# A change to a kernel

A Trainium2 kernel in Tile for eight cores. Each change is traced through the code before it is run; then its result is given, and at the end why.

## The reference

~~~python
import numpy as np
import jax
import jax.numpy as jnp
def _softmax(x, axis=-1):
    return jax.nn.softmax(x, axis=axis)
def _gelu(x):
    return jax.nn.gelu(x, approximate=True)
def _silu(x):
    return jax.nn.silu(x)
def _sigmoid(x):
    return jax.nn.sigmoid(x)
def _layernorm(x, axis=-1, eps=1e-5):
    m = jnp.mean(x, axis=axis, keepdims=True)
    v = jnp.var(x, axis=axis, keepdims=True)
    return (x - m) / jnp.sqrt(v + eps)
def _scatter_add(tgt, idx, src, axis=0):
    return tgt.at[idx].add(src)
def _segment_sum(src, seg, n):
    return jax.ops.segment_sum(src, seg, n)
kernel_name = 'mk_adj_resnorm_d2_adj_128_e95858'
def setup_float32(seed: int = 0):
    np.random.seed(seed)
    _w = jnp.asarray
    def _rec_inputs():
        import jax
        import jax.numpy as jnp
        _gk = jax.random.key(0)
        x = -0.000929 + 1 * jax.random.normal(jax.random.fold_in(_gk, 1), (3327, 128), jnp.float32)
        _w = (1.0 + jnp.arange(3327, dtype=jnp.float32)) ** -0.5
        _w = _w / _w.mean()
        _pij = jnp.clip(0.00480914 * _w[:, None] * _w[None, :], 0.0, 1.0)
        _a = jax.random.uniform(jax.random.fold_in(_gk, 2), (3327, 3327)) < _pij
        _a = jnp.logical_or(_a, jnp.eye(3327, dtype=bool))
        _af = _a.astype(jnp.float32)
        adj = _af
        return x, adj
    x, adj = _rec_inputs()
    def _L0_gnn_setup():
        import jax, jax.numpy as jnp
        import numpy as np
        N = 8192
        D = 128
        EDGE_P = 0.005
        key = jax.random.key(0)
        kx, ka, kb = jax.random.split(key, 3)
        x = jax.random.normal(kx, (N, D), dtype=jnp.float32)
        adj = (jax.random.uniform(ka, (N, N)) < EDGE_P).astype(jnp.float32)
        adj = jnp.maximum(adj, jnp.eye(N, dtype=jnp.float32))
        beta = jax.random.uniform(kb, (1,), dtype=jnp.float32)
        return {'x': x, 'adj': adj, 'beta': beta}
    _L0_gnn_all = _L0_gnn_setup()
    _L0_gnn_in = {k: v for k, v in _L0_gnn_all.items() if k in ('beta', )}
    del _L0_gnn_all
    def _L1_gnn_setup():
        import jax, jax.numpy as jnp
        import numpy as np
        N = 1024
        D = 128
        H = 8
        key = jax.random.key(0)
        ks = jax.random.split(key, 7)
        s = (D * H) ** (-0.5)
        return {'x': jax.random.normal(ks[0], (N, D), dtype=jnp.float32), 'spatial_encoding': jax.random.normal(ks[1], (N, N), dtype=jnp.float32), 'edge_encoding': jax.random.normal(ks[2], (N, N), dtype=jnp.float32), 'Wq': jax.random.normal(ks[3], (D * H, D), dtype=jnp.float32) * s, 'Wk': jax.random.normal(ks[4], (D * H, D), dtype=jnp.float32) * s, 'Wv': jax.random.normal(ks[5], (D * H, D), dtype=jnp.float32) * s, 'Wo': jax.random.normal(ks[6], (D, D * H), dtype=jnp.float32) * s}
    _L1_gnn_all = _L1_gnn_setup()
    _L1_gnn_in = {k: v for k, v in _L1_gnn_all.items() if k in ('Wq', 'Wk', 'Wv', 'Wo', )}
    del _L1_gnn_all
    return {
        "x": x,
        "adj": adj,
        "L0_gnn_beta": _L0_gnn_in["beta"],
        "L1_gnn_Wq": _L1_gnn_in["Wq"],
        "L1_gnn_Wk": _L1_gnn_in["Wk"],
        "L1_gnn_Wv": _L1_gnn_in["Wv"],
        "L1_gnn_Wo": _L1_gnn_in["Wo"],
    }
def reference_float32(x, adj, L0_gnn_beta, L1_gnn_Wq, L1_gnn_Wk, L1_gnn_Wv, L1_gnn_Wo):
    import jax
    import jax.numpy as jnp
    def _L0_gnn_ref(x, adj, beta):
        import jax, jax.numpy as jnp
        import numpy as np
        N = 8192
        D = 128
        EDGE_P = 0.005
        norm2 = jnp.linalg.norm(x, axis=1, keepdims=True)
        cos = beta[0] * (x @ x.T) / (norm2 @ norm2.T + 1e-07)
        masked = cos + (1.0 - adj) * -1000000000.0
        P = jax.nn.softmax(masked, axis=1)
        return P @ x
    def _L1_gnn_ref(x, spatial_encoding, edge_encoding, Wq, Wk, Wv, Wo):
        import jax, jax.numpy as jnp
        import numpy as np
        N = 1024
        D = 128
        H = 8
        n, d = x.shape
        h = Wq.shape[0] // d
        scale = d ** (-0.5)
        q = (x @ Wq.T).reshape(d, n, h)
        k = (x @ Wk.T).reshape(d, n, h)
        v = (x @ Wv.T).reshape(d, n, h)
        a = jnp.einsum('dnh,dmh->dnm', q, k) * scale
        a = a + spatial_encoding + edge_encoding
        a = jax.nn.softmax(a, axis=2)
        out = jnp.einsum('dnm,dmh->dnh', a, v)
        out = out.reshape(n, h * d)
        return out @ Wo.T
    x = _layernorm(x + _L0_gnn_ref(x, adj, L0_gnn_beta), axis=-1)
    x = _layernorm(x + _L1_gnn_ref(x, adj, adj, L1_gnn_Wq, L1_gnn_Wk, L1_gnn_Wv, L1_gnn_Wo), axis=-1)
    return x
def setup_inputs():
    return {k: jnp.asarray(v).astype(jnp.bfloat16) for k, v in setup_float32(0).items()}
def reference(**inputs):
    out = reference_float32(**{k: v.astype(jnp.float32) for k, v in inputs.items()})
    return jax.tree.map(lambda v: v.astype(jnp.bfloat16), out)
~~~

## The kernel

This version passes the check below. Lines that stand in the diff are not repeated here, as marked.

~~~python
import concourse.bass as bass
import concourse.tile as tile
from concourse import mybir
from concourse.masks import make_identity
from concourse.kernels.custom_comms.mesh import tile_mesh_allgather_device
N = 3327
NP = 3328
D = 128
H = 8
NT = 26
NBK = 8
BW = 416
HG = 4
# ... lines 14 to 37 stand in the diff
    wq, wk, wv, wo = ins["L1_gnn_Wq"], ins["L1_gnn_Wk"], ins["L1_gnn_Wv"], ins["L1_gnn_Wo"]
    out = outs[0]
    pid = nc.partition_id()
    r416 = pid * 416
    row_first = (r416 + 3326) % 3327
# ... lines 43 to 374 stand in the diff
        i0, nr = RT[t]
        p0 = 1 if t == 0 else 0
        g0 = i0 + p0 - 1
        eng = nc.sync if t % 2 == 0 else nc.scalar
# ... lines 379 to 383 stand in the diff
~~~

## The check

Each version is built for the chip and then run in the instruction-level simulator with its race detector on. The run must end, and the outputs must be finite and agree with the reference within bounds. A version can fail by a data race, a semaphore race, a deadlock, NaN or inf, wrong values, a read of memory that it has not written, or a refusal by the build. The simulator fills memory that was never written with NaN and refuses most reads of bytes that still belong to an earlier tile. Tile gives a tile its slot at its first write; tiles of one tag take their slots in the order in which the code first writes them, while other ready work may be reordered; a deadlock over slots is found when the kernel is built.

## Change 1, to the kernel above

~~~diff
--- before.py
+++ after.py
@@ -14,24 +14,18 @@
 GL = 417 * 128
 PAD = 144
 OTL = PAD + 53376
+CH = 416
 GROUPS = [list(range(8))]
 BF = mybir.dt.bfloat16
 F32 = mybir.dt.float32
 ACTF = mybir.ActivationFunctionType
 ALU = mybir.AluOpType
 AX = mybir.AxisListType
+PSUM = bass.MemoryType.PSUM
+LR = 105
 RT = [(0, 104), (104, 104), (208, 104), (312, 105)]
 def input_shard_spec():
     return {}
-def layernorm(nc, pool, h, nr, out, mhalf):
-    st = pool.tile([128, 6], F32, name="ln_st")
-    mv = pool.tile([128, 2], F32, name="ln_mv")
-    rs = pool.tile([128, 1], F32, name="ln_rs")
-    nc.vector.bn_stats(out=st[:nr], in_=h)
-    nc.vector.bn_aggr(out=mv[:nr], in_=st[:nr])
-    nc.gpsimd.tensor_scalar(out=rs[:nr], in0=mv[:nr, 1:2], scalar1=1e-5, scalar2=None, op0=ALU.add)
-    nc.gpsimd.tensor_tensor(out=rs[:nr], in0=rs[:nr], in1=mhalf[:nr], op=ALU.pow)
-    nc.vector.tensor_scalar(out=out, in0=h, scalar1=mv[:nr, 0:1], scalar2=rs[:nr], op0=ALU.subtract, op1=ALU.mult)
 def kernel(tc, ins, outs):
     nc = tc.nc
     x, adj, beta = ins["x"], ins["adj"], ins["L0_gnn_beta"]
@@ -43,332 +37,406 @@
     row_last = (r416 + 415) % 3327
     off = 128 - pid * 16
     qkv_d = [nc.dram_tensor(n, [H, GL], BF) for n in ("q_scr", "k_scr", "v_scr")]
-    ot_d = nc.dram_tensor("o_scr", [H, OTL], BF)
+    ot_d = nc.dram_tensor("o_scr", [H + 1, OTL], F32)
     e_d = nc.dram_tensor("e_scr", [NBK, 128, NT * BW], BF)
-    persist = tc.alloc_tile_pool(name="persist", bufs=1)
+    pools = []
+    def mkpool(name, bufs, **kw):
+        p = tc.alloc_tile_pool(name=name, bufs=bufs, **kw)
+        pools.append(p)
+        return p
+    persist = mkpool("persist", 1)
+    lw = mkpool("lw", 1)
+    epool = mkpool("epool", 2)
+    qk = mkpool("qk", 2)
+    ps_s = mkpool("ps_s", 2, space=PSUM)
+    ps_v = mkpool("ps_v", 1, space=PSUM)
+    pro = tc.alloc_tile_pool(name="pro", bufs=1)
     ident = persist.tile([128, 128], BF, name="ident")
     make_identity(nc, ident[:])
-    sel = persist.tile([128, 4, 32], F32, name="sel")
-    nc.gpsimd.memset(sel[:], 0.0)
-    nc.gpsimd.affine_select(out=sel[:], in_=sel[:], compare_op=ALU.not_equal, fill=1.0, base=-8,
-                            pattern=[[-32, 4], [0, 32]], channel_multiplier=1)
     x1 = persist.tile([128, 4, D], F32, name="x1")
     woT = persist.tile([128, H, D], BF, name="woT")
     fin = persist.tile([128, 4, D], BF, name="fin")
-    zpad = persist.tile([8, PAD], BF, name="zpad")
-    nc.gpsimd.memset(zpad[:], 0.0)
-    nc.gpsimd.dma_start(out=ot_d[:, 0:PAD], in_=zpad[:])
-    nc.gpsimd.dma_start(out=ot_d[:, PAD + 16 * N:OTL], in_=zpad[:])
-    nc.gpsimd.memset(fin[:], 0.0)
     mhalf = persist.tile([128, 1], F32, name="mhalf")
-    nc.gpsimd.memset(mhalf[:], -0.5)
+    eps_l0 = persist.tile([128, 1], F32, name="eps_l0")
+    x_nat = persist.tile([128, NT, D], BF, name="x_nat")
+    xT = persist.tile([128, NP], BF, name="xT")
+    nb = persist.tile([128, NP], F32, name="nb")
+    xl = persist.tile([128, 4, D], BF, name="xl")
+    xlT = persist.tile([128, 4, 128], BF, name="xlT")
+    nl = persist.tile([128, 4], F32, name="nl")
+    beta_bc = persist.tile([128, 1], F32, name="beta_bc")
+    wT = [persist.tile([128, H, 128], BF, name=f"wT{i}") for i in range(3)]
+    bnext = persist.tile([128, D], F32, name="bnext")
+    bsend = persist.tile([128, D], F32, name="bsend")
+    bevery = persist.tile([128, 8, D], F32, name="bevery")
     def load_rows(dst, src, t, eng):
         if t == 0:
             eng.dma_start(out=dst[0:1], in_=src[bass.ds(row_first, 1), :])
-            eng.dma_start(out=dst[1:104], in_=src[bass.ds(r416, 103), :])
+            eng.dma_start(out=dst[1:105], in_=src[bass.ds(r416, 104), :])
         elif t < 3:
-            eng.dma_start(out=dst[0:104], in_=src[bass.ds(r416 + (104 * t - 1), 104), :])
+            eng.dma_start(out=dst[0:105], in_=src[bass.ds(r416 + (104 * t - 1), 105), :])
         else:
             eng.dma_start(out=dst[0:104], in_=src[bass.ds(r416 + 311, 104), :])
             eng.dma_start(out=dst[104:105], in_=src[bass.ds(row_last, 1), :])
-    with tc.tile_pool(name="l0", bufs=1) as l0, tc.tile_pool(name="l0w", bufs=2) as l0w, \
-            tc.psum_pool(name="l0ps", bufs=2) as ps, tc.psum_pool(name="l0pt", bufs=2) as pt:
-        x_nat = l0.tile([128, NT, D], BF, name="x_nat")
-        nc.vector.memset(x_nat[:, NT - 1, :], 0.0)
-        nc.sync.dma_start(out=x_nat[:, 0:25, :], in_=x[0:3200, :].rearrange("(t p) c -> p t c", p=128))
-        nc.sync.dma_start(out=x_nat[0:127, 25, :], in_=x[3200:3327, :])
-        xl = l0.tile([128, 4, D], BF, name="xl")
-        nc.vector.memset(xl[:], 0.0)
-        for t in range(4):
-            load_rows(xl[:, t, :], x, t, nc.sync)
-        beta_sb = l0.tile([1, 1], BF, name="beta_sb")
-        nc.sync.dma_start(out=beta_sb[:], in_=beta[:].unsqueeze(0))
-        adjl = []
-        for t in range(4):
-            a = l0.tile([128, N], BF, name=f"adjl{t}")
-            load_rows(a, adj, t, nc.sync if t % 2 == 0 else nc.gpsimd)
-            adjl.append(a)
-        wn = []
-        for i, w in enumerate((wq, wk, wv)):
-            wt = l0.tile([128, 8, D], BF, name=f"w_nat{i}")
-            nc.gpsimd.dma_start(out=wt[:], in_=w[:, :].rearrange("(b p) c -> p b c", p=128))
-            wn.append(wt)
-        wo_nat = l0.tile([128, 1024], BF, name="wo_nat")
-        nc.gpsimd.dma_start(out=wo_nat[:], in_=wo[:, :])
-        ones_bf = l0.tile([128, 128], BF, name="ones_bf")
-        nc.vector.memset(ones_bf[:], 1.0)
-        xT = l0.tile([128, NP], BF, name="xT")
-        xsq = l0.tile([128, NP], BF, name="xsq")
+    def layernorm(h, nr, o):
+        st = lw.tile([128, 6], F32, name="ln_st")
+        mv = lw.tile([128, 2], F32, name="ln_mv")
+        rs = lw.tile([128, 1], F32, name="ln_rs")
+        nc.vector.bn_stats(out=st[:nr], in_=h)
+        nc.vector.bn_aggr(out=mv[:nr], in_=st[:nr])
+        nc.gpsimd.tensor_scalar(out=rs[:nr], in0=mv[:nr, 1:2], scalar1=1e-5, scalar2=None, op0=ALU.add)
+        nc.gpsimd.tensor_tensor(out=rs[:nr], in0=rs[:nr], in1=mhalf[:nr], op=ALU.pow)
+        nc.vector.tensor_scalar(out=o, in0=h, scalar1=mv[:nr, 0:1], scalar2=rs[:nr], op0=ALU.subtract, op1=ALU.mult)
+    def big(name):
+        return lw.tile([128, NP], BF, name=name, tag="big", bufs=4)
+    nc.vector.memset(x_nat[:, NT - 1, :], 0.0)
+    nc.vector.memset(xl[:], 0.0)
+    nc.sync.dma_start(out=x_nat[:, 0:13, :], in_=x[0:1664, :].rearrange("(t p) c -> p t c", p=128))
+    nc.scalar.dma_start(out=x_nat[:, 13:25, :], in_=x[1664:3200, :].rearrange("(t p) c -> p t c", p=128))
+    nc.sync.dma_start(out=x_nat[0:127, 25, :], in_=x[3200:3327, :])
+    load_rows(xl[:, 0, :], x, 0, nc.sync)
+    adj_l0 = big("adj_l0")
+    load_rows(adj_l0[:, 0:N], adj, 0, nc.scalar)
+    beta_sb = pro.tile([1, 1], BF, name="beta_sb")
+    nc.sync.dma_start(out=beta_sb[:], in_=beta[:].unsqueeze(0))
+    for t in range(1, 4):
+        load_rows(xl[:, t, :], x, t, nc.sync)
+    wn = []
+    for i, w in enumerate((wq, wk, wv)):
+        wt = pro.tile([128, 8, D], BF, name=f"w_nat{i}")
+        nc.sync.dma_start(out=wt[:], in_=w[:, :].rearrange("(b p) c -> p b c", p=128))
+        wn.append(wt)
+    wo_nat = pro.tile([128, 1024], BF, name="wo_nat")
+    nc.sync.dma_start(out=wo_nat[:], in_=wo[:, :])
+    nc.gpsimd.memset(mhalf[:], -0.5)
+    nc.gpsimd.memset(eps_l0[:], 1e-7)
+    nc.gpsimd.memset(fin[:], 0.0)
+    nc.gpsimd.memset(bnext[:], 0.0)
+    nc.gpsimd.memset(bsend[:], 0.0)
+    zpad = pro.tile([H + 1, PAD], F32, name="zpad")
+    nc.gpsimd.memset(zpad[:], 1.0)
+    nc.gpsimd.memset(zpad[0:H], 0.0)
+    nc.gpsimd.dma_start(out=ot_d[:, 0:PAD], in_=zpad[:])
+    nc.gpsimd.dma_start(out=ot_d[:, PAD + 16 * N:OTL], in_=zpad[:])
+    ones_bf = pro.tile([128, 128], BF, name="ones_bf")
+    nc.vector.memset(ones_bf[:], 1.0)
+    def stile(shape, dt):
+        return ps_s.tile(shape, dt, name="s", tag="s")
+    xsq = pro.tile([128, NP], BF, name="xsq")
+    for t0 in range(0, NT, 8):
+        n = min(8, NT - t0)
+        p = stile([128, 8, 128], BF)
+        for k in range(n):
+            nc.tensor.transpose(p[:, k, :], x_nat[:, t0 + k, :], ident[:])
+        src = p[:, 0:n, :].rearrange("p a b -> p (a b)")
+        nc.vector.tensor_copy(out=xT[:, t0 * 128:(t0 + n) * 128], in_=src)
+        nc.vector.tensor_mul(out=xsq[:, t0 * 128:(t0 + n) * 128], in0=xT[:, t0 * 128:(t0 + n) * 128],
+                             in1=xT[:, t0 * 128:(t0 + n) * 128])
+    nl2 = pro.tile([128, 4], F32, name="nl2")
+    sqj = pro.tile([128, 128], F32, name="sqj")
+    for t in range(4):
+        nc.scalar.activation(out=sqj[:], in_=xl[:, t, :], func=ACTF.Square, accum_out=nl2[:, t:t + 1])
+    nc.scalar.activation(out=nl[:], in_=nl2[:], func=ACTF.Sqrt)
+    for c0 in range(0, NP, 1536):
+        w = min(1536, NP - c0)
+        p = stile([128, 3, 512], F32)
+        for k in range(0, w, 512):
+            ww = min(512, w - k)
+            nc.tensor.matmul(p[:, k // 512, 0:ww], ones_bf[:], xsq[:, c0 + k:c0 + k + ww], start=True, stop=True)
+        nc.scalar.activation(out=nb[:, c0:c0 + w], in_=p[:].rearrange("p a b -> p (a b)")[:, 0:w], func=ACTF.Sqrt)
+    p = ps_v.tile([128, 4, 128], BF, name="misc", tag="misc")
+    for t in range(4):
+        nc.tensor.transpose(p[:, t, :], xl[:, t, :], ident[:])
+    nc.vector.tensor_copy(out=xlT[:], in_=p[:])
+    pb = ps_v.tile([128, 1], F32, name="misc", tag="misc")
+    nc.tensor.matmul(pb[:], ones_bf[0:1, :], beta_sb[:], start=True, stop=True)
+    nc.vector.tensor_copy(out=beta_bc[:], in_=pb[:])
+    def l0_mask(cs, adjt, nr, c0, w):
+        md = lw.tile([128, CH], F32, name="madd", bufs=2)
+        nc.gpsimd.tensor_scalar(out=md[:nr, 0:w], in0=adjt[:nr, c0:c0 + w], scalar1=1e9, scalar2=-1e9,
+                                op0=ALU.mult, op1=ALU.add)
+        nc.vector.scalar_tensor_tensor(out=cs[:nr, c0:c0 + w], in0=cs[:nr, c0:c0 + w], scalar=beta_bc[:nr],
+                                       in1=md[:nr, 0:w], op0=ALU.mult, op1=ALU.add)
+    def l0_softmax(st):
+        nr = st["nr"]
+        mx = lw.tile([128, 1], F32, name="mx")
+        nc.vector.tensor_reduce(out=mx[:nr], in_=st["mxs"][:nr], op=ALU.max, axis=AX.X, negate=True)
+        pr = big("pr")
+        nc.gpsimd.memset(pr[:, N:NP], 0.0)
+        sm = lw.tile([128, 1], F32, name="sm")
+        nc.scalar.activation(out=pr[:nr, 0:N], in_=st["cs"][:nr, 0:N], func=ACTF.Exp, bias=mx[:nr], scale=1.0,
+                             accum_out=sm[:nr])
+        st["pr"], st["sm"] = pr, sm
+        st["prT"] = lw.tile([128, NT, 106], BF, name="prT")
+    def l0_tr(st, t0, mk):
+        nr, n = st["nr"], min(8, NT - t0)
+        p = mk([128, 8, 128], BF)
+        for k in range(n):
+            nc.tensor.transpose(p[:, k, :nr], st["pr"][:nr, (t0 + k) * 128:(t0 + k + 1) * 128], ident[:nr, :nr])
+        nc.vector.tensor_copy(out=st["prT"][:, t0:t0 + n, :nr], in_=p[:, 0:n, :nr])
+    def l0_pv(st, t, mk):
+        nr = st["nr"]
+        po = mk([128, 128], F32)
+        for k in range(NT):
+            nc.tensor.matmul(po[:nr], st["prT"][:, k, :nr], x_nat[:, k, :], start=(k == 0), stop=(k == NT - 1))
+        rv = lw.tile([128, 1], F32, name="rv")
+        nc.vector.reciprocal(out=rv[:nr], in_=st["sm"][:nr])
+        hh = lw.tile([128, D], F32, name="hh")
+        nc.vector.scalar_tensor_tensor(out=hh[:nr], in0=po[:nr], scalar=rv[:nr], in1=xl[:nr, t, :],
+                                       op0=ALU.mult, op1=ALU.add)
+        layernorm(hh[:nr], nr, x1[:nr, t, :])
+        x1b = lw.tile([128, D], BF, name="x1b")
+        nc.vector.tensor_copy(out=x1b[:nr], in_=x1[:nr, t, :])
+        st["x1b"] = x1b
+    def l0_x1t(st, mk):
+        nr = st["nr"]
+        p = mk([128, 128], BF)
+        nc.tensor.transpose(p[:, :nr], st["x1b"][:nr], ident[:nr, :nr])
+        st["x1T"] = lw.tile([128, 128], BF, name="x1T")
+        nc.vector.tensor_copy(out=st["x1T"][:, :nr], in_=p[:, :nr])
+    def l0_qkv(st, t, i, k, mk, use_act):
+        nr, i0 = st["nr"], RT[t][0]
+        q0 = 0 if t == 0 else 1
+        p = mk([128, 512], F32)
+        nc.tensor.matmul(p[:nr], st["x1T"][:, :nr], wT[i][:].rearrange("c h m -> c (h m)")[:, k * 512:(k + 1) * 512],
+                         start=True, stop=True)
+        qs = lw.tile([128, 4, 128], BF, name="qs", bufs=4)
+        o = qs[:nr].rearrange("p h m -> p (h m)")
+        if use_act:
+            nc.scalar.copy(out=o, in_=p[:nr])
+        else:
+            nc.vector.tensor_copy(out=o, in_=p[:nr])
+        nc.sync.dma_start(out=qkv_d[i][4 * k:4 * k + 4, (i0 + q0) * 128:(i0 + nr) * 128].rearrange("h (i m) -> i h m", m=128),
+                          in_=qs[q0:nr])
+    def e_part(e, a, nr, s0, skip, t0, mk):
+        n = min(8, NT - t0)
+        p = mk([128, 8, 128], BF)
+        full = n if t0 + n < NT else n - 1
+        for k in range(n):
+            m0 = (t0 + k) * 128
+            mr = min(128, N - m0)
+            nc.tensor.transpose(p[:mr, k, :nr], a[:nr, m0:m0 + mr], ident[:nr, :nr])
+        w = nr - skip
+        nc.scalar.activation(out=e[:, t0:t0 + full, s0:s0 + w], in_=p[:, 0:full, skip:nr], func=ACTF.Exp, scale=2.0)
+        if full < n:
+            nc.scalar.activation(out=e[:127, NT - 1, s0:s0 + w], in_=p[:127, n - 1, skip:nr], func=ACTF.Exp, scale=2.0)
+    st0 = {"nr": LR}
+    cs0 = lw.tile([128, NP], F32, name="cs")
+    st0["cs"] = cs0
+    st0["mxs"] = lw.tile([128, 8], F32, name="mxs")
+    nr = st0["nr"]
+    nc.scalar.activation(out=cs0[:nr, 0:N], in_=nb[:nr, 0:N], func=ACTF.Ln, scale=nl[:nr, 0:1], bias=eps_l0[:nr])
+    nc.scalar.activation(out=cs0[:nr, 0:N], in_=cs0[:nr, 0:N], func=ACTF.Exp, scale=-1.0)
+    for ci, c0 in enumerate(range(0, N, 3 * CH)):
+        w3 = min(3 * CH, N - c0)
+        p = stile([128, 3, 512], F32)
+        for k in range(0, w3, CH):
+            ww = min(CH, w3 - k)
+            nc.tensor.matmul(p[:nr, k // CH, 0:ww], xlT[:, 0, :nr], xT[:, c0 + k:c0 + k + ww], start=True, stop=True)
+        for k in range(0, w3, CH):
+            ww = min(CH, w3 - k)
+            c = c0 + k
+            nc.vector.tensor_mul(out=cs0[:nr, c:c + ww], in0=p[:nr, k // CH, 0:ww], in1=cs0[:nr, c:c + ww])
+            l0_mask(cs0, adj_l0, nr, c, ww)
+            nc.vector.tensor_reduce(out=st0["mxs"][:nr, c // CH:c // CH + 1], in_=cs0[:nr, c:c + ww], op=ALU.max, axis=AX.X)
+    l0_softmax(st0)
+    for t0 in range(0, NT, 8):
+        l0_tr(st0, t0, stile)
+    for i in range(3):
+        p = stile([128, 8, 128], BF)
+        for b in range(8):
+            nc.tensor.transpose(p[:, b, :], wn[i][:, b, :], ident[:])
+        nc.vector.tensor_copy(out=wT[i][:].rearrange("c h m -> c m h"), in_=p[:].rearrange("c b (q h) -> c (b q) h", h=H))
+    p = stile([128, 8, 128], BF)
+    for h in range(H):
+        nc.tensor.transpose(p[:, h, :], wo_nat[:].rearrange("o (m h) -> o h m", h=H)[:, h, :], ident[:])
+    nc.vector.tensor_copy(out=woT[:], in_=p[:])
+    l0_pv(st0, 0, stile)
+    l0_x1t(st0, stile)
+    for k in range(2):
+        for i in range(3):
+            l0_qkv(st0, 0, i, k, stile, i != 1)
+    e_own = epool.tile([128, NT, BW], BF, name="E")
+    nc.gpsimd.memset(e_own[:, NT - 1, :], 1.0)
+    for s in range(4):
+        nr = RT[s][1]
+        if s == 0:
+            a = adj_l0
+        else:
+            a = big("adj_own")
+            load_rows(a[:, 0:N], adj, s, nc.scalar)
         for t0 in range(0, NT, 8):
-            n = min(8, NT - t0)
-            p = pt.tile([128, 8, 128], BF, name="tr")
-            for k in range(n):
-                nc.tensor.transpose(p[:, k, :], x_nat[:, t0 + k, :], ident[:])
-            src = p[:, 0:n, :].rearrange("p a b -> p (a b)")
-            nc.vector.tensor_copy(out=xT[:, t0 * 128:(t0 + n) * 128], in_=src)
-            nc.scalar.activation(out=xsq[:, t0 * 128:(t0 + n) * 128], in_=src, func=ACTF.Square)
-        xlT = l0.tile([128, 4, 128], BF, name="xlT")
-        p = pt.tile([128, 8, 128], BF, name="tr")
-        for t in range(4):
-            nc.tensor.transpose(p[:, t, :], xl[:, t, :], ident[:])
-        nc.vector.tensor_copy(out=xlT[:], in_=p[:, 0:4, :])
-        nb = l0.tile([128, NP], F32, name="nb")
-        for c0 in range(0, NP, 1024):
-            w = min(1024, NP - c0)
-            p = ps.tile([128, 2, 512], F32, name="s")
-            for k in range(0, w, 512):
-                ww = min(512, w - k)
-                nc.tensor.matmul(p[:, k // 512, 0:ww], ones_bf[:], xsq[:, c0 + k:c0 + k + ww], start=True, stop=True)
-            nc.scalar.activation(out=nb[:, c0:c0 + w], in_=p[:].rearrange("p a b -> p (a b)")[:, 0:w], func=ACTF.Sqrt)
-        nl2 = l0.tile([128, 4], F32, name="nl2")
-        nl = l0.tile([128, 4], F32, name="nl")
-        sq_junk = l0.tile([128, 128], F32, name="sq_junk")
-        for t in range(4):
-            nc.scalar.activation(out=sq_junk[:], in_=xl[:, t, :], func=ACTF.Square, accum_out=nl2[:, t:t + 1])
-        nc.scalar.activation(out=nl[:], in_=nl2[:], func=ACTF.Sqrt)
-        pb = ps.tile([128, 2, 512], F32, name="s")
-        nc.tensor.matmul(pb[:, 0, 0:1], ones_bf[0:1, :], beta_sb[:], start=True, stop=True)
-        beta_bc = l0.tile([128, 1], F32, name="beta_bc")
-        nc.vector.tensor_copy(out=beta_bc[:], in_=pb[:, 0, 0:1])
-        wT = []
-        for i in range(3):
-            p = pt.tile([128, 8, 128], BF, name="tr")
-            for b in range(8):
-                nc.tensor.transpose(p[:, b, :], wn[i][:, b, :], ident[:])
-            wt = l0.tile([128, H, 128], BF, name=f"wT{i}")
-            nc.vector.tensor_copy(out=wt[:].rearrange("c h m -> c m h"),
-                                  in_=p[:].rearrange("c b (q h) -> c (b q) h", h=H))
-            wT.append(wt)
-        p = pt.tile([128, 8, 128], BF, name="tr")
-        for h in range(H):
-            nc.tensor.transpose(p[:, h, :], wo_nat[:].rearrange("o (m h) -> o h m", h=H)[:, h, :], ident[:])
-        nc.vector.tensor_copy(out=woT[:], in_=p[:])
-        x1T = l0.tile([128, 4, 128], BF, name="x1T")
-        for t in range(4):
-            nr = RT[t][1]
-            den = l0w.tile([128, N], F32, name="den")
-            nc.vector.tensor_scalar(out=den[:nr], in0=nb[:nr, 0:N], scalar1=nl[:nr, t:t + 1], scalar2=1e-7,
-                                    op0=ALU.mult, op1=ALU.add)
-            nc.vector.reciprocal(out=den[:nr], in_=den[:nr])
-            madd = l0w.tile([128, N], F32, name="madd")
-            nc.scalar.activation(out=madd[:nr], in_=adjl[t][:nr], func=ACTF.Copy, scale=1e9, bias=-1e9)
-            cs = l0w.tile([128, N], F32, name="cs")
-            for c0 in range(0, N, 1024):
-                w = min(1024, N - c0)
-                p = ps.tile([128, 2, 512], F32, name="s")
-                for k in range(0, w, 512):
-                    ww = min(512, w - k)
-                    nc.tensor.matmul(p[:nr, k // 512, 0:ww], xlT[:, t, :nr], xT[:, c0 + k:c0 + k + ww], start=True, stop=True)
-                nc.vector.tensor_tensor(out=cs[:nr, c0:c0 + w], in0=p[:nr].rearrange("p a b -> p (a b)")[:, 0:w],
-                                        in1=den[:nr, c0:c0 + w], op=ALU.mult)
-            nc.vector.scalar_tensor_tensor(out=cs[:nr], in0=cs[:nr], scalar=beta_bc[:nr], in1=madd[:nr],
-                                           op0=ALU.mult, op1=ALU.add)
-            mx = l0w.tile([128, 1], F32, name="mx")
-            nc.vector.tensor_reduce(out=mx[:nr], in_=cs[:nr], op=ALU.max, axis=AX.X, negate=True)
-            pr = l0w.tile([128, NP], BF, name="pr")
-            nc.gpsimd.memset(pr[:, N:NP], 0.0)
-            sm = l0w.tile([128, 1], F32, name="sm")
-            nc.scalar.activation(out=pr[:nr, 0:N], in_=cs[:nr], func=ACTF.Exp, bias=mx[:nr], scale=1.0, accum_out=sm[:nr])
-            prT = l0w.tile([128, NT, 106], BF, name="prT")
-            for t0 in range(0, NT, 8):
-                n = min(8, NT - t0)
-                p = pt.tile([128, 8, 128], BF, name="tr")
-                for k in range(n):
-                    nc.tensor.transpose(p[:, k, :nr], pr[:nr, (t0 + k) * 128:(t0 + k + 1) * 128], ident[:nr, :nr])
-                nc.vector.tensor_copy(out=prT[:, t0:t0 + n, :nr], in_=p[:, 0:n, :nr])
-            po = pt.tile([128, 128], F32, name="po", bufs=1)
-            for k in range(NT):
-                nc.tensor.matmul(po[:nr], prT[:, k, :nr], x_nat[:, k, :], start=(k == 0), stop=(k == NT - 1))
-            rv = l0w.tile([128, 1], F32, name="rv")
-            nc.vector.reciprocal(out=rv[:nr], in_=sm[:nr])
-            hh = l0w.tile([128, D], F32, name="hh")
-            nc.vector.scalar_tensor_tensor(out=hh[:nr], in0=po[:nr], scalar=rv[:nr], in1=xl[:nr, t, :],
-                                           op0=ALU.mult, op1=ALU.add)
-            layernorm(nc, l0w, hh[:nr], nr, x1[:nr, t, :], mhalf)
-            x1b = l0w.tile([128, D], BF, name="x1b")
-            nc.vector.tensor_copy(out=x1b[:nr], in_=x1[:nr, t, :])
-            p = pt.tile([128, 8, 128], BF, name="tr")
-            nc.tensor.transpose(p[:, 0, :nr], x1b[:nr], ident[:nr, :nr])
-            nc.vector.tensor_copy(out=x1T[:, t, :nr], in_=p[:, 0, :nr])
-            for i in range(3):
-                p = ps.tile([128, 2, 512], F32, name="s")
-                for k in range(2):
-                    nc.tensor.matmul(p[:nr, k, :], x1T[:, t, :nr],
-                                     wT[i][:].rearrange("c h m -> c (h m)")[:, k * 512:(k + 1) * 512], start=True, stop=True)
-                qs = l0w.tile([128, H, 128], BF, name="qs", bufs=4)
-                if i == 1:
-                    nc.vector.tensor_copy(out=qs[:nr].rearrange("p h m -> p (h m)"), in_=p[:nr].rearrange("p a b -> p (a b)"))
-                else:
-                    nc.scalar.copy(out=qs[:nr].rearrange("p h m -> p (h m)"), in_=p[:nr].rearrange("p a b -> p (a b)"))
-                i0 = RT[t][0]
-                nc.sync.dma_start(out=qkv_d[i][:, i0 * 128:(i0 + nr) * 128].rearrange("h (i m) -> i h m", m=128), in_=qs[:nr])
-    main = tc.alloc_tile_pool(name="main", bufs=1)
-    epool = tc.alloc_tile_pool(name="epool", bufs=2)
-    work = tc.alloc_tile_pool(name="work", bufs=4)
-    small = tc.alloc_tile_pool(name="small", bufs=2)
-    ps_s = tc.alloc_tile_pool(name="ps_s", bufs=2, space=bass.MemoryType.PSUM)
-    ps_v = tc.alloc_tile_pool(name="ps_v", bufs=1, space=bass.MemoryType.PSUM)
-    qT = main.tile([128, HG, NP], BF, name="qT")
-    kT = main.tile([128, HG, NP], BF, name="kT")
-    vA = main.tile([128, HG, NT, 128], BF, name="vA")
-    nc.gpsimd.memset(qT[:], 0.0)
-    nc.gpsimd.memset(kT[:], 1.0)
-    for hg in range(HG):
-        for j in range(4):
-            d = hg * 4 + j
-            nc.sync.dma_start(out=qT[32 * j:32 * j + 8, hg, 0:N], in_=qkv_d[0][:, bass.ds(off + d * N, N)])
-            nc.sync.dma_start(out=kT[32 * j:32 * j + 8, hg, 0:N], in_=qkv_d[1][:, bass.ds(off + d * N, N)])
-    def build_v(hg):
-        vT = small.tile([128, NP], BF, name="vT", bufs=1)
-        nc.gpsimd.memset(vT[:], 1.0)
+            e_part(e_own, a, nr, max(104 * s - 1, 0), 1 if s == 0 else 0, t0, stile)
+    tile_mesh_allgather_device(tc, e_d[:, :, :], e_own[:].rearrange("p a b -> p (a b)"), "R p f -> S R p f",
+                               replica_groups=GROUPS)
+    e_cur = epool.tile([128, NT, BW], BF, name="E")
+    nc.gpsimd.memset(e_cur[:, NT - 1, :], 1.0)
+    for s in range(4):
+        a = big("adj_b0")
+        nc.sync.dma_start(out=a[0:104, 0:N], in_=adj[104 * s:104 * s + 104, :])
+        for t0 in range(0, NT, 8):
+            e_part(e_cur, a, 104, 104 * s, 0, t0, stile)
+    pro.release()
+    work = mkpool("work", 5, reuse_waits="tile")
+    small = mkpool("small", 1, reuse_waits="tile")
+    def misc(shape, dt):
+        return ps_v.tile(shape, dt, name="misc", tag="misc")
+    def load_qk(hg):
+        qT = qk.tile([128, NP], BF, name="qT")
+        kT = qk.tile([128, NP], BF, name="kT")
+        vT = big("vT")
+        nc.gpsimd.memset(qT[:], 0.0)
+        nc.gpsimd.memset(kT[:], 1.0)
+        nc.gpsimd.memset(vT[:, 0:N], 1.0)
         nc.gpsimd.memset(vT[:, N:NP], 0.0)
         for j in range(4):
             d = hg * 4 + j
-            nc.gpsimd.dma_start(out=vT[32 * j:32 * j + 8, 0:N], in_=qkv_d[2][:, bass.ds(off + d * N, N)])
-        for t0 in range(0, NT, 8):
-            n = min(8, NT - t0)
-            p = ps_v.tile([128, 8, 128], BF, name="misc")
-            for k in range(n):
-                nc.tensor.transpose(p[:, k, :], vT[:, (t0 + k) * 128:(t0 + k + 1) * 128], ident[:])
-            nc.vector.tensor_copy(out=vA[:, hg, t0:t0 + n, :], in_=p[:, 0:n, :])
-    def load_adj_block(b):
-        tiles = []
-        for s in range(4):
-            a = work.tile([104, N], BF, name="adjb", bufs=4)
-            n0 = b * BW + s * 104
-            nr = min(104, N - n0)
-            nc.sync.dma_start(out=a[:nr], in_=adj[n0:n0 + nr, :])
-            tiles.append((a, nr))
-        return tiles
-    def build_e_start(b):
-        e = epool.tile([128, NT, BW], BF, name="E")
-        nc.gpsimd.memset(e[:, NT - 1, :], 1.0)
-        if b == NBK - 1:
-            nc.gpsimd.memset(e[:, :, BW - 1:BW], 1.0)
-        return e, load_adj_block(b)
-    def build_e_part(e, tiles, t0):
-        p = ps_v.tile([128, 2, 512], BF, name="misc")
-        nw = sum(nr for _, nr in tiles)
-        mr = 128
-        for k in range(2):
-            m0 = (t0 + k) * 128
-            mr = min(128, N - m0)
-            for s, (a, nr) in enumerate(tiles):
-                nc.tensor.transpose(p[:mr, k, s * 104:s * 104 + nr], a[:nr, m0:m0 + mr], ident[:nr, :nr])
-        if mr == 128:
-            nc.scalar.activation(out=e[:, t0:t0 + 2, 0:nw], in_=p[:, :, 0:nw], func=ACTF.Exp, scale=2.0)
-        else:
-            nc.scalar.activation(out=e[:, t0, 0:nw], in_=p[:, 0, 0:nw], func=ACTF.Exp, scale=2.0)
-            nc.scalar.activation(out=e[:mr, t0 + 1, 0:nw], in_=p[:mr, 1, 0:nw], func=ACTF.Exp, scale=2.0)
-    bsend = main.tile([128, D], F32, name="bsend")
-    nc.gpsimd.memset(bsend[:], 0.0)
-    bevery = main.tile([128, 8, D], F32, name="bevery")
-    bnext = main.tile([128, D], F32, name="bnext")
-    nc.gpsimd.memset(bnext[:], 0.0)
+            for i, tl in enumerate((qT, kT, vT)):
+                eng = nc.sync if (i + j) % 2 == 0 else nc.gpsimd
+                eng.dma_start(out=tl[32 * j:32 * j + 8, 0:N], in_=qkv_d[i][:, bass.ds(off + d * N, N)])
+        vA = qk.tile([128, NT, 80], BF, name="vA")
+        nc.gpsimd.memset(vA[:, :, 64:80], 0.0)
+        return {"qT": qT, "kT": kT, "vT": vT, "vA": vA}
+    def build_v(h, t0, mk):
+        n = min(8, NT - t0)
+        p = mk([128, 8, 128], BF)
+        for k in range(n):
+            nc.tensor.transpose(p[:, k, :], h["vT"][:, (t0 + k) * 128:(t0 + k + 1) * 128], ident[:])
+        nc.vector.tensor_copy(out=h["vA"][:, t0:t0 + n, 0:64].rearrange("p a (j c) -> p a j c", c=16),
+                              in_=p[:, 0:n, :].rearrange("p a (j c) -> p a j c", c=32)[:, :, :, 0:16])
     def finish_rows(t):
         i0, nr = RT[t]
-        orow = small.tile([128, H, 128], BF, name="orow", bufs=1)
+        orow = small.tile([128, H + 1, 128], F32, name="orow")
         nc.sync.dma_start(out=orow[:nr],
                           in_=ot_d[:, bass.ds(PAD - off + i0 * 128, nr * 128)].rearrange("h (i m) -> i h m", m=128))
-        p = ps_v.tile([128, 8, 128], BF, name="misc")
+        rec = small.tile([128, 128], F32, name="rec")
+        nc.vector.reciprocal(out=rec[:nr], in_=orow[:nr, H, :])
+        on = small.tile([128, H, 128], BF, name="on")
+        nc.vector.tensor_mul(out=on[:nr], in0=orow[:nr, 0:H, :], in1=rec[:nr].unsqueeze(1).to_broadcast([nr, H, 128]))
+        p = misc([128, 8, 128], BF)
         for h in range(H):
-            nc.tensor.transpose(p[:, h, :nr], orow[:nr, h, :], ident[:nr, :nr])
-        oT = small.tile([128, H, 128], BF, name="oT", bufs=1)
+            nc.tensor.transpose(p[:, h, :nr], on[:nr, h, :], ident[:nr, :nr])
+        oT = small.tile([128, H, 128], BF, name="oT")
         nc.vector.tensor_copy(out=oT[:, :, :nr], in_=p[:, :, :nr])
-        py = ps_v.tile([128, 512], F32, name="misc")
+        py = misc([128, D], F32)
         for h in range(H):
-            nc.tensor.matmul(py[:nr, 0:D], oT[:, h, :nr], woT[:, h, :], start=(h == 0), stop=(h == H - 1))
+            nc.tensor.matmul(py[:nr], oT[:, h, :nr], woT[:, h, :], start=(h == 0), stop=(h == H - 1))
         hh = small.tile([128, D], F32, name="hh2")
         if t == 0:
-            nc.vector.tensor_copy(out=bsend[0:1, :], in_=py[0:1, 0:D])
-        nc.vector.tensor_add(out=hh[:nr], in0=py[:nr, 0:D], in1=x1[:nr, t, :])
+            nc.vector.tensor_copy(out=bsend[0:1, :], in_=py[0:1])
+        nc.vector.tensor_add(out=hh[:nr], in0=py[:nr], in1=x1[:nr, t, :])
         if t == 3:
             nc.vector.tensor_add(out=hh[:nr], in0=hh[:nr], in1=bnext[:nr])
-        layernorm(nc, small, hh[:nr], nr, fin[:nr, t, :], mhalf)
+        layernorm(hh[:nr], nr, fin[:nr, t, :])
         if t == 0:
             tile_mesh_allgather_device(tc, bevery[:], bsend[:], "R p f -> S p R f", replica_groups=GROUPS)
             nc.gpsimd.dma_start(out=bnext[104:105, :], in_=bevery[0:1, bass.ds((pid + 1) % 8, 1), :])
     scale = float(D) ** -0.5
-    build_v(0)
-    e0, adj0 = build_e_start(0)
-    for t0 in range(0, NT, 2):
-        build_e_part(e0, adj0, t0)
-    nc.sync.dma_start(out=e_d[0], in_=e0[:].rearrange("p a b -> p (a b)"))
+    def l0_tasks(t):
+        st = {"nr": LR}
+        nr = st["nr"]
+        def begin():
+            st["cs"] = lw.tile([128, NP], F32, name="cs")
+            st["mxs"] = lw.tile([128, 8], F32, name="mxs")
+            st["adj"] = big("adj_bg")
+            load_rows(st["adj"][:, 0:N], adj, t, nc.sync)
+        def chunk(c):
+            c0, w = c * CH, min(CH, N - c * CH)
+            cs = st["cs"]
+            nc.vector.tensor_scalar(out=cs[:nr, c0:c0 + w], in0=nb[:nr, c0:c0 + w], scalar1=nl[:nr, t:t + 1],
+                                    scalar2=1e-7, op0=ALU.mult, op1=ALU.add)
+            for q0 in range(0, w, 104):
+                qw = min(104, w - q0)
+                nc.vector.reciprocal(out=cs[:nr, c0 + q0:c0 + q0 + qw], in_=cs[:nr, c0 + q0:c0 + q0 + qw])
+            p = misc([128, CH], F32)
+            nc.tensor.matmul(p[:nr, 0:w], xlT[:, t, :nr], xT[:, c0:c0 + w], start=True, stop=True)
+            nc.vector.tensor_mul(out=cs[:nr, c0:c0 + w], in0=p[:nr, 0:w], in1=cs[:nr, c0:c0 + w])
+            l0_mask(cs, st["adj"], nr, c0, w)
+            nc.vector.tensor_reduce(out=st["mxs"][:nr, c:c + 1], in_=cs[:nr, c0:c0 + w], op=ALU.max, axis=AX.X)
+        tasks = [begin] + [lambda c=c: chunk(c) for c in range(8)]
+        tasks.append(lambda: l0_softmax(st))
+        tasks += [lambda t0=t0: l0_tr(st, t0, misc) for t0 in range(0, NT, 8)]
+        tasks.append(lambda: l0_pv(st, t, misc))
+        tasks.append(lambda: l0_x1t(st, misc))
+        tasks += [lambda i=i, k=k: l0_qkv(st, t, i, k, misc, False) for k in range(2) for i in range(3)]
+        return tasks
+    hd = load_qk(0)
+    for t0 in range(0, NT, 8):
+        build_v(hd, t0, stile)
+    heads = {0: hd}
+    gs = []
+    for t0 in range(0, 24, 3):
+        for j in range(4):
+            gs.append([(t0 + q, (j + q) % 4) for q in range(3)])
+    gs += [[(24, 0), (24, 1), (24, 2)], [(25, 0), (25, 1), (25, 2)], [(24, 3), (25, 3)]]
+    NG = len(gs)
+    flat = [p for g in gs for p in g]
+    first = {j: min(i for i, p in enumerate(flat) if p[1] == j) for j in range(4)}
+    final = {j: max(i for i, p in enumerate(flat) if p[1] == j) for j in range(4)}
     units = [(hg, b) for hg in range(HG) for b in range(NBK)]
-    e_cur = e0
     pend = []
     def emit_av(item):
-        hg, b, pr, pairs, av, last = item
+        hg, b, pr, pairs, av, base = item
+        vA = heads[hg]["vA"]
         for k, (t, j) in enumerate(pairs):
-            nc.tensor.matmul(av[32 * j:32 * j + 32, 0:BW], vA[:, hg, t, 32 * j:32 * j + 32], pr[:, k, :],
-                             start=(t == 0), stop=(t == NT - 1))
-        if last:
-            finish_unit(hg, b, av)
-    def finish_unit(hg, b, av):
-        osb = small.tile([128, BW], F32, name="osb")
-        nc.vector.tensor_copy(out=osb[:], in_=av[:, 0:BW])
-        pd = ps_v.tile([128, 512], F32, name="misc")
-        nc.tensor.matmul(pd[:, 0:BW], sel[:].rearrange("p a b -> p (a b)"), osb[:], start=True, stop=True)
-        rec = small.tile([128, BW], F32, name="rec")
-        nc.vector.reciprocal(out=rec[:], in_=pd[:, 0:BW])
-        on = small.tile([128, BW], BF, name="on")
-        nc.vector.tensor_mul(out=on[:], in0=osb[:], in1=rec[:])
-        nw = min(BW, N - b * BW)
-        for j in range(4):
-            c0 = PAD + (hg * 4 + j) * N + b * BW
-            nc.gpsimd.dma_start(out=ot_d[:, c0:c0 + nw], in_=on[32 * j:32 * j + 8, 0:nw])
+            nc.tensor.matmul(av[32 * j:32 * j + 32, 0:BW], vA[:, t, 16 * j:16 * j + 32], pr[:, k, :],
+                             start=(base + k == first[j]), stop=(base + k == final[j]))
+        if base + len(pairs) == len(flat):
+            osb = small.tile([128, BW], F32, name="osb", bufs=2)
+            nw = min(BW, N - b * BW)
+            nc.vector.tensor_copy(out=osb[:], in_=av[:, 0:BW])
+            for j in range(4):
+                c0 = PAD + (hg * 4 + j) * N + b * BW
+                (nc.sync if j % 2 else nc.gpsimd).dma_start(out=ot_d[:, c0:c0 + nw], in_=osb[32 * j:32 * j + 9, 0:nw])
     with tc.manual_schedule(engines={mybir.EngineType.PE}):
+        bg = []
+        gcount = 0
         for ui, (hg, b) in enumerate(units):
-            nxt = None
+            if b == 0 and hg + 1 < HG:
+                bg = l0_tasks(hg + 1)
+            e_next = None
             if ui + 1 < len(units):
-                nhg, nb_ = units[ui + 1]
-                if nhg == 0:
-                    nxt = build_e_start(nb_)
-                else:
-                    en = epool.tile([128, NT, BW], BF, name="E")
-                    nc.sync.dma_start(out=en[:].rearrange("p a b -> p (a b)"), in_=e_d[nb_])
-                    nxt = (en, None)
+                e_next = epool.tile([128, NT, BW], BF, name="E")
+                nc.sync.dma_start(out=e_next[:].rearrange("p a b -> p (a b)"), in_=e_d[units[ui + 1][1]])
             av = ps_v.tile([128, 512], F32, name="av")
-            allp = [(t, j) for t in range(NT) for j in range(4)]
-            gs = [allp[i:i + 3] for i in range(0, len(allp), 3)]
-            etodo = list(range(0, NT, 2)) if nxt is not None and nxt[1] is not None else []
+            h = heads[hg]
+            base = 0
             for gi, pairs in enumerate(gs):
                 n = len(pairs)
-                s = ps_s.tile([128, 3, 512], F32, name="s")
+                s = stile([128, 3, 512], F32)
                 for k, (t, j) in enumerate(pairs):
-                    nc.tensor.matmul(s[:, k, 0:BW], kT[32 * j:32 * j + 9, hg, t * 128:(t + 1) * 128],
-                                     qT[32 * j:32 * j + 9, hg, b * BW:(b + 1) * BW], start=True, stop=True)
-                pe = work.tile([128, 3, BW], BF, name="pe")
+                    nc.tensor.matmul(s[:, k, 0:BW], h["kT"][32 * j:32 * j + 9, t * 128:(t + 1) * 128],
+                                     h["qT"][32 * j:32 * j + 9, b * BW:(b + 1) * BW], start=True, stop=True)
+                pe = work.tile([128, 3, BW], BF, name="pe", bufs=3)
                 nc.scalar.activation(out=pe[:, 0:n, :], in_=s[:, 0:n, 0:BW], func=ACTF.Exp, scale=scale)
                 pm = work.tile([128, 3, BW], BF, name="pm")
-                k = 0
-                while k < n:
-                    t = pairs[k][0]
-                    k2 = k
-                    while k2 < n and pairs[k2][0] == t:
-                        k2 += 1
-                    nc.vector.tensor_mul(out=pm[:, k:k2, :], in0=pe[:, k:k2, :],
-                                         in1=e_cur[:, t, :].unsqueeze(1).to_broadcast([128, k2 - k, BW]))
-                    k = k2
-                pend.append((hg, b, pm, pairs, av, gi == len(gs) - 1))
-                if len(pend) > 2:
-                    emit_av(pend.pop(0))
-                if etodo and gi >= 6 and gi % 2 == 0:
-                    build_e_part(nxt[0], nxt[1], etodo.pop(0))
-                if gi == 12 and b == 2 and hg + 1 < HG:
-                    build_v(hg + 1)
+                ts = [t for t, _ in pairs]
+                if ts[0] == ts[-1]:
+                    ev = e_cur[:, ts[0], :].unsqueeze(1).to_broadcast([128, n, BW])
+                else:
+                    ev = e_cur[:, ts[0]:ts[0] + n, :]
+                nc.vector.tensor_mul(out=pm[:, 0:n, :], in0=pe[:, 0:n, :], in1=ev)
+                pend.append((hg, b, pm, pairs, av, base))
+                base += n
+                gcount += 1
+                if gcount % 2 == 0:
+                    while len(pend) > 2:
+                        emit_av(pend.pop(0))
+                if 1 <= b and gi % 7 == 3 and bg:
+                    bg.pop(0)()
+                if hg + 1 < HG and b == 7:
+                    assert not bg
+                    if gi == 0:
+                        heads[hg + 1] = load_qk(hg + 1)
+                    elif gi >= 18 and gi % 4 == 2 and gi < 34:
+                        build_v(heads[hg + 1], (gi - 18) // 4 * 8, misc)
                 if gi == 24 and b == 0 and hg > 0:
                     finish_rows(hg - 1)
-            while etodo:
-                build_e_part(nxt[0], nxt[1], etodo.pop(0))
-            if nxt is not None:
-                if nxt[1] is not None:
-                    nc.sync.dma_start(out=e_d[units[ui + 1][1]], in_=nxt[0][:].rearrange("p a b -> p (a b)"))
-                e_cur = nxt[0]
+            e_cur = e_next
         while pend:
             emit_av(pend.pop(0))
         finish_rows(3)
-    every = main.tile([128, 8, 4 * D], BF, name="every")
+    every = epool.tile([128, 8, 4 * D], BF, name="every", tag="E")
     tile_mesh_allgather_device(tc, every[:], fin[:].rearrange("p a b -> p (a b)"), "R p f -> S p R f", replica_groups=GROUPS)
     o7 = out[0:2912, :].rearrange("(r i) o -> i r o", i=416)
     for t in range(4):
@@ -379,5 +447,5 @@
         eng.dma_start(out=o7[g0:g0 + nr - p0], in_=every[p0:nr, 0:7, t * D:(t + 1) * D])
         nr7 = nr if t < 3 else 104
         eng.dma_start(out=out[2912 + g0:2912 + g0 + nr7 - p0, :], in_=every[p0:nr7, 7, t * D:(t + 1) * D])
-    for pool in (ps_v, ps_s, small, work, epool, main, persist):
+    for pool in reversed(pools):
         pool.release()
~~~

### Trace

**Step 1. Hunks in order.**
- Constants: `CH = 416`, `PSUM`, `LR = 105`. `layernorm` becomes a closure over pool `lw`.
- `ot_d` becomes `[H + 1, OTL]` F32. New pools: `persist`, `lw`, `epool`, `qk`, `ps_s`, `ps_v`, and `pro`, later replaced by `work` and `small`.
- `load_rows` brings 105 rows for t = 0, 1, 2.
- The layer-0 work is split into helpers. Tile 0 runs up front and tiles 1 to 3 as background tasks on tag `misc`.
- Each core builds one E block from its own rows and all-gathers it into `e_d`. Block 0 is also built locally.
- Q, K and V are loaded per `hg`. `vA` shrinks to 80 columns, `sel` goes, and row 8 of `ot_d` carries the denominators.
- Score groups mix t and j. `every` takes a slot of tag `E`.

**Step 2. Row coverage.** `LR` is 105 but `RT` has 104. Do the tiles overlap in `qkv_d`? The write is `(i0 + q0) * 128:(i0 + nr) * 128`, with q0 = 0 only for t = 0. The row ranges are 0..104, 105..208, 209..312 and 313..416: disjoint and complete. Rows loaded: t = 1 takes 105 rows from r416+103, so partition 0 is local row 104, matching i0. On core 7, t = 3 reads 3223..3326 and `row_last` is 3327 % 3327 = 0, which is in bounds.

**Step 3. Is `qkv_d` written before each load?** `load_qk(hg)` reads up to `off + (4*hg+4)*N`, worst with off = 128.
- hg 0: 13436, against 105·128 = 13440 written.
- hg 1: 26744 against 26752.
- hg 2: 40052 against 40064.
- hg 3: 53360 against 53376.

The extra row is exactly what makes each load sufficient. A task list has 1+8+1+4+1+1+6 = 22 entries. Pops occur at gi = 3, 10, 17, 24, 31 from b = 1, five a unit, so the list is empty during b = 5. `assert not bg` at b = 7 holds, and the writes precede the load in code.

**Step 4. E blocks.** For s = 0, `skip` = 1 and s0 = 0 give columns 0..102. For s = 1, s0 = 103 and width 104 give 103..206. Then 207..310, then 311..415 with nr = 105. No gap appears. At t0 = 24, n = 2 and full = 1, so tile 25 uses partitions 0..126, and its partition 127 was set to 1.0 by the memset. Core 7's column 415 comes from row 0; it is finite and dropped by `nw = 415`. The gather pattern "R p f -> S R p f" fits `e_d[NBK, 128, NT*BW]`. The body of `tile_mesh_allgather_device` is not printed, so a DRAM destination stays unjudged.

**Step 5. Accumulation in `av`.** The groups give 8·4·3 = 96 pairs and the tails 3+3+2 = 8, which is 104 = 26·4, each pair once. `start=(base + k == first[j])` marks one start per j. Could j = 1's start erase j = 0's partial sum in the same bank? The output is `av[32 * j:32 * j + 32]`. The Trainium skill's PSUM page says a first matmul clears bits over the bank on only the quadrants written. Each j owns one quadrant, so the sums survive.

**Step 6. The 80-column `vA`.** Weights are `vA[:, t, 16*j:16*j+32]`. For j = 0 they are columns 0..31: eight values, eight ones, then j = 1's sixteen as unused rows. For j = 3 they are 48..79, with 64..79 zeroed by `memset(vA[:, :, 64:80], 0.0)`. Row 32j+8 is therefore the denominator, and `osb[32 * j:32 * j + 9]` sends nine rows to nine. The padded key 3327 has `vT` = 0, so it adds to neither. `build_v` runs at gi = 18, 22, 26, 30, giving t0 = 0, 8, 16, 24, all before unit (hg+1, 0).

**Step 7. Reads of `ot_d`.** `zpad` is 1.0 with rows 0..7 zeroed, so the pad denominators are 1 and `reciprocal` stays finite. On core 7, PAD − off = 128. finish_rows(0) ends at 13440 against 144+13308 = 13452 written; t = 1: 26752 against 26760; t = 2: 40064 against 40068; t = 3: 53504 against OTL = 53520. The b = 7 leftovers in `pend` are emitted by the next unit's first few groups, well before gi = 24. All bytes read have a writer earlier in the code.

**Step 8. PSUM and slot order.** `s` is 3 banks × 2, `misc` 1, `av` 1: exactly 8. The three matmuls of a group may sit in different row tiles, but each k writes its own bank, so the row-tile collision does not arise. `pm` has 5 slots. After an even group two items remain in `pend`, then two more come, so four are live; pm 2k+2 takes the slot of 2k−3, whose matmuls were issued at group 2k. PE program order holds no cycle. `big` has 4 slots: adj_l0, pr, adj_own ×3, adj_b0 ×4, vT, then adj_bg and pr together. Each holder's last reader comes before the claim that needs its slot. E alternates two slots; `e_next` waits for the unit before the current one, all of whose multiplies come earlier.

**Step 9. SBUF bytes** (32-byte rounding).
- persist: 256+2048+2048+1024+64+6656+6656+13312+2048+64+6144+512+512+4096 = 45440.
- lw: 96+26624+3328+13312+128+5536+1024+4096 = 54144.
- epool 43264; qk 2·(6656+6656+4160) = 34944. Subtotal 177792.
- With pro (about 16.3 KB) it is about 194 KB. With work 7488+12480 and small 4608+512+2048+2048+512+3328 = 13056, the total is 210816.

About 208 KiB is available, leaving about 2,000 bytes. Any space the collective helper takes is not printed. The old main phase sums to 209536 with the same helper, 1280 fewer, so a refusal remains a modest possibility.

**Step 10. Operands and numerics.** GpSimd's `l0_mask` half touches only SBUF (`md`, `adjt`, BF in, F32 out). VectorE instructions on PSUM take one PSUM input each. `Ln(nb*nl + 1e-7)` then `Exp(-·)` is the reciprocal of the reference's denominator, and `eps_l0` is set by memset first. The maxima fill columns 0..7 of `mxs`, the last chunk 415 wide, before the reduction reads all eight. In `pr`, column N is zeroed, and `x_nat` tile 25 row 127 is zero. The odd-count (105) bf16 transposes zero one extra half-word, as the PSUM page warns; that is column 105 of a 128-wide slot, which nobody reads. `skip:nr` starts a bf16 PSUM read at 2 bytes, legal by the element-alignment rule.

**Step 11. Weighing.** No certain fault was met. The residual risks are the gather into DRAM, `reuse_waits="tile"` on the late pools, and about 2,000 bytes of slack. The riskiest new access is `load_qk` reading rows produced by background tasks; `qkv_d[i][4 * k:4 * k + 4, (i0 + q0) * 128:(i0 + nr) * 128]` with nr = 105 closes it by 4 to 16 elements. The forecast is that the version passes.

Verdict before the run: it passes the check (chance of passing: 77 in 100).

### Result

The version passed the check.

## Why change 1 passed

A near version produced NaN or inf:

~~~text
concourse.bass_interp.WorkerFailure: Worker process crashed during simulation: 1 (exit code 1), 3 (exit code 1), 5 (exit code 1)
Worker 1 raised bass_rust.NonfiniteError: q_scr has 992 nan elements, 3.7270814547640514%
(The other workers' errors are in this exception's `raised`, and on stderr.)
~~~

From that version to this one (the hunks that bear on the fault; 3 others are left out):

~~~diff
--- before.py
+++ after.py
@@ -23,4 +23,5 @@
 AX = mybir.AxisListType
 PSUM = bass.MemoryType.PSUM
+LR = 105
 RT = [(0, 104), (104, 104), (208, 104), (312, 105)]
 def input_shard_spec():
@@ -72,7 +73,7 @@
         if t == 0:
             eng.dma_start(out=dst[0:1], in_=src[bass.ds(row_first, 1), :])
-            eng.dma_start(out=dst[1:104], in_=src[bass.ds(r416, 103), :])
+            eng.dma_start(out=dst[1:105], in_=src[bass.ds(r416, 104), :])
         elif t < 3:
-            eng.dma_start(out=dst[0:104], in_=src[bass.ds(r416 + (104 * t - 1), 104), :])
+            eng.dma_start(out=dst[0:105], in_=src[bass.ds(r416 + (104 * t - 1), 105), :])
         else:
             eng.dma_start(out=dst[0:104], in_=src[bass.ds(r416 + 311, 104), :])
@@ -196,4 +197,5 @@
     def l0_qkv(st, t, i, k, mk, use_act):
         nr, i0 = st["nr"], RT[t][0]
+        q0 = 0 if t == 0 else 1
         p = mk([128, 512], F32)
         nc.tensor.matmul(p[:nr], st["x1T"][:, :nr], wT[i][:].rearrange("c h m -> c (h m)")[:, k * 512:(k + 1) * 512],
@@ -205,6 +207,6 @@
         else:
             nc.vector.tensor_copy(out=o, in_=p[:nr])
-        nc.sync.dma_start(out=qkv_d[i][4 * k:4 * k + 4, i0 * 128:(i0 + nr) * 128].rearrange("h (i m) -> i h m", m=128),
-                          in_=qs[:nr])
+        nc.sync.dma_start(out=qkv_d[i][4 * k:4 * k + 4, (i0 + q0) * 128:(i0 + nr) * 128].rearrange("h (i m) -> i h m", m=128),
+                          in_=qs[q0:nr])
     def e_part(e, a, nr, s0, skip, t0, mk):
         n = min(8, NT - t0)
@@ -219,5 +221,5 @@
         if full < n:
             nc.scalar.activation(out=e[:127, NT - 1, s0:s0 + w], in_=p[:127, n - 1, skip:nr], func=ACTF.Exp, scale=2.0)
-    st0 = {"nr": RT[0][1]}
+    st0 = {"nr": LR}
     cs0 = lw.tile([128, NP], F32, name="cs")
     st0["cs"] = cs0
@@ -331,5 +334,5 @@
     scale = float(D) ** -0.5
     def l0_tasks(t):
-        st = {"nr": RT[t][1]}
+        st = {"nr": LR}
         nr = st["nr"]
         def begin():
~~~

The easiest place to break is the head-group boundary. `load_qk(0)` runs when only row tile 0 has reached `qkv_d`; the later tiles come as background tasks. Its last slice, `bass.ds(off + d * N, N)` with d = 3, ends at `off` + 13308, which is 13436 for `off` = 128.

With `LR = 105`, tile 0 writes 105·128 = 13440 elements per head, 4 more than needed. Later groups keep 8, 12 and 16 spare. The longer loads in `load_rows` supply the extra row, and `q0` makes each later tile start after it, so each row of `qkv_d` has one writer.

The near version used `RT[0][1]` = 104 rows, hence 13312 elements. The read ran 124 past them in each of 8 heads: 992 elements of an 8·3327 = 26616 read, or 3.727%, exactly the message for `q_scr`. The counts fit `off` = 128, which is core 0; the message names worker 1, and how workers map to cores is not printed.

The deciding rule comes from the check: memory never written holds NaN. Row 104 was written only by a later task, after the load in code order. The near version's 3 other hunks are not printed; the message names only `q_scr`, and no run tests those hunks alone.

On a chip. No chip run of this version is shown, and a pass in the simulator leaves that open.

The trace in hindsight. The forecast was right. Step 3 decided it: 13436 against 13440, 26744 against 26752, 40052 against 40064, 53360 against 53376, with 22 tasks drained five per unit before b = 7. The near run fails on the first of those boundaries.

Step 1 is loose: it lists `persist`, `epool`, `ps_s` and `ps_v` as new pools, though the old code already allocated pools of those names. The recount also gives 104 pairs, 210816 and 209536 bytes, and the `ot_d` ends.

Step 4 left the gather into DRAM open and step 9 the helper's space, both resting on code not printed; step 11 added `reuse_waits="tile"`. The pass settles all three for the build and the simulator.

To carry over. When a producer is split so that a consumer starts after only part of it, compare the last element of the consumer's slice, at the largest runtime offset, with the last element written by then. Here one row of 128 elements per head decided it.
